# A change to a kernel

A Trainium2 kernel in raw Bass. Each change is traced through the code before it is run; then its result is given, and at the end why.

## The inputs

From the reference program:

~~~python
kernel_name = 'mk_cond_seq_d4_seqx_r2_d945b5'
~~~

The reference program's inputs, by name, type and shape:

~~~text
x: float32 [2, 2048, 512]
itok_B_0_15: int32 [2]
itok_B_34_63: int32 [2]
fside_Bx16xSxS_0: float32 [2, 16, 2048, 2048]
condB_theta: float32 [2]
condB_phi: float32 [2]
condB_safetyscore: float32 [2]
mask_Bx1xSxS_bk0: bool [2, 1, 2048, 2048]
L0_cond_down_W: float32 [128, 512]
L0_cond_down_b: float32 [128]
L0_cond_up_W: float32 [512, 128]
L0_cond_up_b: float32 [512]
L0_cond_expert_W: float32 [16, 128, 128]
L0_cond_expert_b: float32 [16, 128]
L0_cond_domain_emb: float32 [16, 128]
L0_cond_ln_gamma: float32 [512]
L0_cond_ln_beta: float32 [512]
L1_cond_W_ada: float32 [512, 1024]
L1_cond_b_ada: float32 [1024]
L1_cond_Wq: float32 [512, 512]
L1_cond_bq: float32 [512]
L1_cond_Wk: float32 [512, 512]
L1_cond_bk: float32 [512]
L1_cond_Wv: float32 [512, 512]
L1_cond_bv: float32 [512]
L1_cond_Wo: float32 [512, 512]
L1_cond_bo: float32 [512]
L1_cond_W1: float32 [512, 2048]
L1_cond_b1: float32 [2048]
L1_cond_W2: float32 [2048, 512]
L1_cond_b2: float32 [512]
L1_cond_g2: float32 [512]
L1_cond_beta2: float32 [512]
L3_cond_U: float32 [512, 32]
L3_cond_V: float32 [512, 32]
L3_cond_safety_bias: float32 [512]
L3_cond_gate_w1: float32 [128, 512]
L3_cond_gate_b1: float32 [128]
L3_cond_gate_w2: float32 [1, 128]
L3_cond_gate_b2: float32 [1]
L3_cond_resp_w: float32 [512, 32]
L3_cond_resp_b: float32 [512]
~~~

## The kernel

This version passes the check below. Parts that the changes do not touch are left out, as marked.

~~~python
import math
from contextlib import ExitStack
import numpy as np
import concourse.bass as bass
from concourse import mybir
F32 = mybir.dt.float32
F32R = mybir.dt.float32r
BF16 = mybir.dt.bfloat16
I32 = mybir.dt.int32
U8 = mybir.dt.uint8
ALU = mybir.AluOpType
ACT = mybir.ActivationFunctionType
AX = mybir.AxisListType
P = 128
D = 512
DC = D // P
HEADS = 16
HD = D // HEADS
# ... lines 19 to 23 left out
TOK = 512
TJ = TOK // P
# ... lines 26 to 29 left out
C_FREQ, C_IOTA, C_IDENT, C_STACK = 0, 2, 2 + EXPERTS, 2 + EXPERTS + P
C_COLS = C_STACK + 2 * HD
# ... lines 32 to 37 left out
def after(eng, sem, n):
    if not isinstance(n, int) or n > 0:
        eng.wait_ge(sem, n)
def shape_constants():
# ... lines 42 to 47 left out
    out[:, C_STACK:C_STACK + 2 * HD] = np.tile(np.eye(2 * HD, dtype=np.float32), (2, 1))
    return out
def rows(ap, n=P):
    return ap.rearrange("(a n) -> a n", a=1).broadcast_to([n, ap.shape[0]])
# ... lines 52 to 82 left out
def embed_stage(nc, net, em):
    B, S = net.B, net.S
    NB = S // TOK
    NT = B * NB
    MPR = B * S // P // NT
    STEPS = RANK // NT
    with ExitStack() as ctx:
# ... lines 90 to 99 left out
        x_t = sb("em_x_t", [P, DC, TOK])
        hid = sb("em_hid", [P, TOK])
        hid2 = sb("em_hid2", [P, TOK])
        rows_of = [sb(f"em_rows{i}", [P, TJ, D]) for i in range(2)]
        minus_half = sb("em_minus_half", [P, TJ])
        eps = sb("em_eps", [P, TJ])
        x1_t = [sb(f"em_x1_t{i}", [P, DC, TOK]) for i in range(2)]
        qk32 = sb("em_qk32", [P, 2, TOK])
# ... lines 108 to 110 left out
        qk_hi = sb("em_qk_hi", [P, 2, DC, TOK], F32R)
        qk_lo = sb("em_qk_lo", [P, 2, DC, TOK], F32R)
        v_out = sb("em_v_out", [P, HEADS, TJ, HD])
        mask_in = sb("em_mask_in", [P, MPR, S], U8)
        mask_out = sb("em_mask_out", [P, 2, S], BF16)
# ... lines 116 to 156 left out
        ps_u = [ctx.enter_context(nc.psum_tensor(f"em_ps_u{i}", [P, 512], F32)) for i in range(2)]
        ps_d = ctx.enter_context(nc.psum_tensor("em_ps_d", [P, 512], F32))
        s_x = sem("em_x_in_done")
        s_const = sem("em_consts_in")
        s_int = sem("em_ints_in")
        s_tab = sem("em_expert_tables_in")
        s_bada = sem("em_ada_bias_in")
        s_dn = sem("em_down_in")
        s_gsw = sem("em_gs_in")
        s_upw = sem("em_up_in")
        s_wada = sem("em_ada_weights_in")
        s_qw = sem("em_wq_in")
        s_kw = sem("em_wk_in")
        s_vw = sem("em_wv_in")
        s_su = sem("em_setup_steps")
        s_ang = sem("em_angles_ready")
        s_sin = sem("em_sines_ready")
        s_sig = sem("em_sigmoid_ready")
        s_silu = sem("em_silu_ready")
        s_expw = sem("em_expert_weights_ready")
        s_adr = sem("em_ada_rows_done")
        s_adrc = sem("em_ada_rows_taken")
        s_ada_st = sem("em_ada_stored")
        s_ada_in = net_sem("em_ada_rows_in")
        s_tr = sem("em_transposed")
        s_tev = sem("em_transposed_taken")
        s_down = sem("em_down_done")
        s_gelu = sem("em_gelu_ready")
        s_exp = sem("em_expert_done")
        s_hid2 = sem("em_expert_ready")
        s_up = sem("em_up_done")
        s_res = sem("em_res_ready")
        s_qk = sem("em_qk_done")
        s_qk32 = sem("em_qk_taken")
        s_split = sem("em_qk_split")
        s_v = sem("em_v_done")
        s_v_out = sem("em_v_ready")
        s_xup = sem("em_x_up_ready")
        s_mv = sem("em_moments")
        s_rs = sem("em_rstd_ready")
        s_cen = sem("em_centred")
        s_x0 = sem("em_affine_ready")
        s_nmr = sem("em_minus_mean_rstd_ready")
        s_u = sem("em_unit_rows_ready")
        s_adt = sem("em_ada_transposed")
        s_adc = sem("em_ada_columns_ready")
        s_link = sem("em_dve_steps")
# ... lines 204 to 209 stand in the diff
        s_mk = sem("em_masks_scaled")
        s_mk_st = [net_sem(f"em_masks_stored{i}") for i in range(2)]
        s_gsr = sem("em_gs_products_ready")
        s_dot = sem("em_gs_dots")
        s_n2 = sem("em_gs_squares")
        s_nrm = sem("em_gs_norms_ready")
        s_gst = sem("em_gs_dots_taken")
        s_gs = sem("em_gs_dve_steps")
        s_gpool = sem("em_gs_pool_steps")
        s_end = sem("em_end_done")
        s_end_out = sem("em_end_taken")
        def batch_of(n):
            return n // NB
        def chunk_x(n, c):
            return c if n == 0 else 4 + 8 * (n - 1) + c
        def chunk_x1(n, c):
            return 8 + 8 * n + c if n < NT - 1 else 4 + 8 * n + c
        block = ctx.enter_context(nc.Block())
        @block.sync
        def _(sp):
            xv = net.given["x"].rearrange("b (t j p) d -> (b t) p j d", j=TJ, p=P)
            uv = net.unit.rearrange("(t j p) d -> t p j d", j=TJ, p=P)
            vv = net.v.rearrange("(t p) (h x) -> t p h x", p=P, h=HEADS)
            mask_v = net.given["mask"].rearrange("b o (t j p) k -> (b o t) p j k", j=MPR, p=P)
            def load_attention_start():
                for i in range(2):
                    sp.wait_ge(s_u_st[i], 16 * NT // 2)
                sp.wait_ge(s_tr, chunk_x1(NT - 1, DC - 1) + 1)
# ... lines 238 to 244 stand in the diff
                for i in range(2):
                    sp.wait_ge(s_mk_st[i], 16 * (NT - 1) * MPR // 2)
                for u in range(net.at.early):
                    net.at.read_bias(sp, u, 0, 0, u)
                    net.at.read_mask(sp, u, u)
            given = net.given
            sp.dma_start(net.consts[:], given["shape_consts"]).then_inc(s_const, 16)
            sp.dma_start(x_in[:], xv[0]).then_inc(s_x, 16)
            sp.dma_start(down[:], given["down_WT"].rearrange("(c p) a -> p c a", p=P)).then_inc(s_dn, 16)
            sp.dma_start(down_b[:], given["down_b"].rearrange("(p a) -> p a", a=1)).then_inc(s_dn, 16)
            sp.dma_start(experts[:], given["expert_WT"].rearrange("e a o -> a e o")).then_inc(s_tab, 16)
            sp.dma_start(up[:], given["up_WT"]).then_inc(s_upw, 16)
            for m, w in enumerate((given["U"], given["V"])):
                sp.dma_start(gs[0][:, m, :, 0:RANK], w.rearrange("(c p) r -> p c r", p=P)).then_inc(s_gsw, 16)
            for to, a in ((up_b, "up_b"), (gamma, "ln_gamma"), (beta, "ln_beta")):
                sp.dma_start(to[:], rows(given[a])).then_inc(s_upw, 16)
            sp.dma_start(w_ada[:], given["W_ada"].rearrange("(c p) n -> p c n", p=P)).then_inc(s_wada, 16)
            sp.dma_start(wq[:], given["Wq"].rearrange("(c p) n -> p c n", p=P)).then_inc(s_qw, 16)
            for k, a in enumerate(("bq", "bk")):
                sp.dma_start(bqk[:, k, :], given[a]).then_inc(s_qw, 16)
            sp.dma_start(wk[:], given["Wk"].rearrange("(c p) n -> p c n", p=P)).then_inc(s_kw, 16)
            sp.dma_start(wv[:], given["Wv"].rearrange("(c p) n -> p c n", p=P)).then_inc(s_vw, 16)
            sp.dma_start(bv[:], rows(given["bv"])).then_inc(s_vw, 16)
            def spread_ada_rows():
                sp.wait_ge(s_adrc, 1)
                sp.dma_start(net.ada, ada_rows[:]).then_inc(s_ada_st, 16)
                sp.wait_ge(s_ada_st, 16)
                flat = net.ada.rearrange("(b k c) p -> b k (c p)", b=B, k=2)
                for b in range(B):
                    sp.dma_start(net.ada_scale[:, b, :], rows(flat[b, 0])).then_inc(s_ada_in, 16)
                    sp.dma_start(net.ada_shift[:, b, :], rows(flat[b, 1])).then_inc(s_ada_in, 16)
            for r in range(NT + 1):
                p = r - 1
                if r + 1 < NT:
                    sp.wait_ge(s_xup, 4 * r + 4)
                    sp.wait_ge(s_tr, chunk_x(r, DC - 1) + 1)
                    sp.dma_start(x_in[:], xv[r + 1]).then_inc(s_x, 16)
                if r >= 1:
                    after(sp, s_mk, MPR * p)
                    sp.dma_start(mask_in[:], mask_v[p]).then_inc(s_mk_in, 16)
                if r == 1:
                    spread_ada_rows()
# ... lines 287 to 297 stand in the diff
                            sp.wait_ge(s_mk, w + 1)
                            sp.dma_start(net.negm[w * P:(w + 1) * P, :], mask_out[:, i, :]).then_inc(s_mk_st[i], 16)
                    sp.wait_ge(s_v_out, 4 * p + 4)
                    sp.dma_start(vv[p], v_out[:].rearrange("p h j d -> p h (j d)")).then_inc(s_v_st, 16)
# ... lines 302 to 308 stand in the diff
        def _(pe):
            ident = net.consts[:, C_IDENT:C_IDENT + P]
            pe.wait_ge(s_const, 16)
            def to_columns(src, t, c):
                after(pe, s_tev, t - 1)
                for j in range(TJ):
                    last = pe.transpose(ps_t[t % 2][:, j * P:(j + 1) * P], src[:, j, c * P:(c + 1) * P], ident)
                last.then_inc(s_tr, 1)
            def x_columns(n, chunks):
                pe.wait_ge(s_x, 16 * (n + 1))
                for c in chunks:
                    to_columns(x_in, chunk_x(n, c), c)
            def x1_columns(n, chunks):
                pe.wait_ge(s_u, 4 * n + 4)
                for c in chunks:
                    to_columns(rows_of[n % 2], chunk_x1(n, c), c)
            def project(p, i):
                g = 12 * p + i
                if p == 0 and i in (0, 4, 8):
                    pe.wait_ge(*((s_qw, 3 * 16), (s_kw, 16), (s_vw, 2 * 16))[i // 4])
                if g == 0:
                    pe.wait_ge(s_adc, 1)
                elif g == 1:
                    pe.wait_ge(s_adrc, 1)
                elif g >= 3:
                    pp, ii = divmod(g - 3, 12)
                    if ii < 8:
                        pe.wait_ge(s_qk32, 8 * pp + ii + 1)
                    else:
                        pe.wait_ge(s_v_out, 4 * pp + ii - 8 + 1)
                cols = x1_t[p % 2]
                m, c = divmod(i, 4)
                for k in range(DC):
                    if i == 0:
                        pe.wait_ge(s_tev, chunk_x1(p, k) + 1)
                    if m < 2:
                        last = pe.matmul(ps_q[g % 3][:], (wq, wk)[m][:, k, c * P:(c + 1) * P], cols[:, k, :],
                                         start=(k == 0), stop=(k == DC - 1))
                    else:
                        last = pe.matmul(ps_q[g % 3][:], cols[:, k, c * P:(c + 1) * P], wv[:, k, :],
                                         start=(k == 0), stop=(k == DC - 1))
                last.then_inc(s_qk if m < 2 else s_v, 1)
            def down_project(n):
                after(pe, s_hid2, n)
                after(pe, s_gst, STEPS * n)
                if n == 0:
                    pe.wait_ge(s_dn, 2 * 16)
# ... lines 356 to 363 left out
            def up_project(n, parts):
# ... lines 365 to 367 left out
                for j in parts:
                    after(pe, s_res, 4 * n + j - 1)
# ... lines 370 to 474 left out
        def _(act):
# ... lines 476 to 482 left out
            for c in range(2 * DC):
                part = given["b_ada"][c * P:(c + 1) * P].rearrange("(p a) -> p a", a=1)
                act.dma_start(b_ada[:, c:c + 1], part).then_inc(s_bada, 16)
# ... lines 486 to 504 left out
            def take_qk(p, i):
# ... lines 506 to 510 left out
                after(act, s_split, 8 * p + i - 1)
                act.activation(qk32[:, i % 2, :], ps_q[g % 3][:], ACT.Identity,
                               bias=bqk[:, k, c:c + 1]).then_inc(s_qk32, 1)
            def unit_rows(n):
                act.wait_ge(s_nmr, n + 1)
                res = rows_of[n % 2]
# ... lines 517 to 519 left out
            def mask(p, j):
                w = MPR * p + j
                act.wait_ge(s_mk_in, 16 * (p + 1))
                after(act, s_mk_st[w % 2], 16 * (w // 2))
# ... lines 524 to 565 left out
                pool.tensor_tensor(gs_norm[:, 2:4], gs_norm[:, 2:4], gs_eps[:], ALU.add).then_inc(s_nrm, 1)
            def root(n, half):
                link = Chain(pool, s_plink, 4 + 2 * n + half)
                pool.wait_ge(s_mv, 2 * n + half + 1)
                link(pool.tensor_tensor(rstd[:, half, :], mv[:, half, :, 1], eps[:], ALU.add))
                pool.tensor_tensor(rstd[:, half, :], rstd[:, half, :], minus_half[:], ALU.pow).then_inc(s_rs, 1)
            for r in range(NT):
                gs_norms(r, 0)
                root(r, 0)
                gs_norms(r, 1)
                root(r, 1)
                gs_norms(r, 2)
                gs_norms(r, 3)
            for u in range(net.at.early):
                pool.wait_ge(net.at.s_bias[u], 16)
                pool.wait_ge(net.at.s_nm[u], 16)
                cols = net.at.tiles[u][:, 0:net.at.pool_columns]
                pool.tensor_tensor(cols, cols, net.at.negm[u][:, 0:net.at.pool_columns], ALU.add).then_inc(net.at.s_pool, 1)
        @block.vector
        def _(dve):
            v = nc.vector
            unscale = 1.0 / math.sqrt(HD)
            def gs_products(src, step):
                step(v.tensor_tensor(gs_prod[:], src[:], src[:, :, :, 0:1].broadcast_to([P, 2, DC, RANK + 1]), ALU.mult))
                v.tensor_reduce(gs_part[:], gs_prod[:].rearrange("p m c r -> p m r c"), AX.X, ALU.add).then_inc(s_gsr, 1)
            dots = ps_d[:, 0:2 * (RANK + 1)].rearrange("p (m r) -> p m r", m=2)
            def gs_squares(n, k):
                dve.wait_ge(s_dot, STEPS * n + k + 1)
                v.tensor_copy(gs_norm[:, 0:2].unsqueeze(2), dots[:, :, 0:1]).then_inc(s_n2, 1)
            def gs_project(n, k):
                i = STEPS * n + k
                src, to = gs[i % 2], gs[(i + 1) % 2]
                step = Chain(dve, s_gs, i * 6 + 3)
                dve.wait_ge(s_nrm, i + 1)
                step(v.reciprocal(gs_norm[:, 2:4], gs_norm[:, 2:4]))
                over = gs_norm[:, 2:4].unsqueeze(2)
                v.tensor_tensor(gs_coef[:], dots[:, :, 1:RANK + 1], over.broadcast_to([P, 2, RANK]),
                                ALU.mult).then_inc(s_gst, 1)
                step(v.tensor_tensor(gs_col[:], src[:, :, :, 0], over.broadcast_to([P, 2, DC]), ALU.mult))
                dve.wait_ge(s_gst, i + 1)
                step(v.tensor_copy(gsq[:, :, :, i:i + 1], gs_col[:].unsqueeze(3)))
                step(v.tensor_tensor(gs_proj[:], gs_col[:].unsqueeze(3).broadcast_to([P, 2, DC, RANK]),
                                     gs_coef[:].unsqueeze(2).broadcast_to([P, 2, DC, RANK]), ALU.mult))
                step(v.tensor_tensor(to[:, :, :, 0:RANK], src[:, :, :, 1:RANK + 1], gs_proj[:], ALU.subtract))
                gs_products(to, step)
            def split(p, i):
                k, c = divmod(i, 4)
# ... lines 613 to 619 stand in the diff
                v.scalar_tensor_tensor(qk_lo[:, k, c, :], frm, factor, qk_hi[:, k, c, :].bitcast(F32),
                                       ALU.mult, ALU.subtract).then_inc(s_split, 1)
            def residual(n, j):
                dve.wait_ge(s_up, 4 * n + j + 1)
                if j == 0:
                    dve.wait_ge(s_xup, 4 * n + 4)
                    if n >= 2:
                        dve.wait_ge(s_tr, chunk_x1(n - 2, DC - 1) + 1)
                        dve.wait_ge(s_u_st[n % 2], 16 * (n // 2))
                v.tensor_tensor(rows_of[n % 2][:, j, :], ps_u[j % 2][:], x_up[:, j, :], ALU.add).then_inc(s_res, 1)
            def add_up_bias(n, parts):
                for j in parts:
                    dve.wait_ge(s_x, 16 * (n + 1))
                    v.tensor_tensor(x_up[:, j, :], x_in[:, j, :], up_b[:], ALU.add).then_inc(s_xup, 1)
            def row_stats(n, half, j):
                dve.wait_ge(s_res if half == 0 else s_x0, 4 * n + j + 1)
                return v.bn_stats(stats[:, j, :], rows_of[n % 2][:, j, :])
            def moments(n, half, last):
                link = Chain(dve, s_link, 2 * n + half)
                link(last)
                v.memset(wait_cell[:], 0.0)
                for j in range(TJ):
                    last = v.bn_aggr(mv[:, half, j, :], stats[:, j, :])
                last.then_inc(s_mv, 1)
            def centred(n, j):
                if j == 0:
                    dve.wait_ge(s_mv, 2 * n + 1)
                v.scalar_tensor_tensor(rows_of[n % 2][:, j, :], rows_of[n % 2][:, j, :], mv[:, 0, j, 0:1], gamma[:], ALU.subtract,
                                       ALU.mult).then_inc(s_cen, 1)
            def affine(n, j):
                if j == 0:
                    dve.wait_ge(s_rs, 2 * n + 1)
                dve.wait_ge(s_cen, 4 * n + j + 1)
                v.scalar_tensor_tensor(rows_of[n % 2][:, j, :], rows_of[n % 2][:, j, :], rstd[:, 0, j:j + 1], beta[:], ALU.mult,
                                       ALU.add).then_inc(s_x0, 1)
            def minus_mean(n):
                dve.wait_ge(s_rs, 2 * n + 2)
                v.scalar_tensor_tensor(nmr[:], mv[:, 1, :, 0], -1.0, rstd[:, 1, :], ALU.mult, ALU.mult).then_inc(s_nmr, 1)
            def take_v(p, j):
                g = 12 * p + 8 + j
                dve.wait_ge(s_v, 4 * p + j + 1)
                if j == 0:
                    after(dve, s_v_st, 16 * p)
                if p == 0 and j == 0:
                    dve.wait_ge(s_vw, 2 * 16)
                v.tensor_tensor(v_out[:, :, j, :], ps_q[g % 3][:].rearrange("p (h d) -> p h d", d=HD),
                                bv[:].rearrange("p (h d) -> p h d", d=HD), ALU.add).then_inc(s_v_out, 1)
# ... lines 667 to 674 left out
            def angles():
# ... lines 676 to 690 left out
                for part in (TWO_PI_HI, TWO_PI_MID, TWO_PI_LO):
                    link(v.scalar_tensor_tensor(ang[:], turns[:], -part, ang[:], ALU.mult, ALU.add))
# ... lines 693 to 695 left out
            def expert_weights(b):
# ... lines 697 to 708 left out
                for k, (table, picked) in enumerate(((exp_bias, hotv), (exp_emb, hot))):
# ... lines 710 to 722 left out
            def take_ada():
# ... lines 724 to 727 left out
                for k in range(2):
                    link(v.tensor_tensor(by_kind[:, k], ps_q[0][:, k * DC * B:(k + 1) * DC * B].rearrange("p (c b) -> p c b", b=B),
                                         bias_of[:, k, :].unsqueeze(2).broadcast_to([P, DC, B]), ALU.add))
# ... lines 731 to 754 left out
            for r in range(NT + 1):
                p, front, back = r - 1, r < NT, r >= 1
                if front:
                    dve.wait_ge(s_exp, r + 1)
                    after(dve, s_up, 4 * r)
# ... lines 760 to 835 left out
                    gs_squares(r, 3)
                if r + 1 < NT:
                    add_up_bias(r + 1, range(TJ))
                if back:
                    take_v(p, 2)
                if front:
                    gs_project(r, 3)
                if r == 0:
                    take_ada_rows()
                    expert_weights(1)
                if back:
                    take_v(p, 3)
def attention_buffers(nc, net, ctx, place):
    S = net.S
    RING = 8
    SPAN = RING * P
    def sb(name, shape, dt=F32):
        return place.enter_context(nc.sbuf_tensor(name, shape, dt))
    def sem(name):
        return ctx.enter_context(nc.semaphore(name))
    at = Parts()
    at.early = 3
    at.pool_columns = S - 256
    at.k_st, at.q_st, at.v_sb, at.tiles, at.negm = [None] * 2, [None] * 2, [None] * 2, [None] * RING, [None] * RING
    def kqv(i):
        at.k_st[i] = sb(f"at_k_stack{i}", [P, S], F32R)
        at.q_st[i] = sb(f"at_q_stack{i}", [P, SPAN], F32R)
        at.v_sb[i] = sb(f"at_v{i}", [P, S // P, HD])
    kqv(0)
    at.negm[0] = sb("at_negmask0", [P, S], BF16)
    at.p_t = [sb(f"at_prob_t{i}", [P, 2, S // P, P]) for i in range(2)]
    at.tiles[0] = sb("at_tiles0", [P, S])
    for s in range(1, RING):
        at.tiles[s] = sb(f"at_tiles{s}", [P, S])
        at.negm[s] = sb(f"at_negmask{s}", [P, S], BF16)
    kqv(1)
    at.cx_sb = sb("at_ctx_parts", [P, P])
    at.cx_all = sb("at_ctx_rows", [P, RING, D])
    at.rmin = sb("at_rmin", [P, RING, 2])
    at.rsum = sb("at_rsum", [P, RING])
    at.rinv = sb("at_rinv", [P, 2])
    at.s_bias = [sem(f"at_bias_in{i}") for i in range(RING)]
    at.s_nm = [sem(f"at_negmask_in{i}") for i in range(RING)]
    at.s_kin = [sem(f"at_k_in{i}") for i in range(2)]
    at.s_qin = [sem(f"at_q_in{i}") for i in range(2)]
    at.s_vin = [sem(f"at_v_in{i}") for i in range(2)]
    at.s_pool = sem("at_bias_masked")
# ... lines 883 to 898 stand in the diff
    def read_mask(sp, s, w):
        sp.dma_start(at.negm[s][:], mask_v[w]).then_inc(at.s_nm[s], 16)
    at.read_bias, at.read_kq, at.read_v, at.read_mask = read_bias, read_kq, read_v, read_mask
    return at
def attention_stage(nc, net):
    B, S = net.B, net.S
    QB = S // P
    RING = 8
    PCOLS = S - 256
    HALF = S // 2
    SPAN = RING * P
    QH = S // SPAN
    NH = B * QH * HEADS
    NU = NH * RING
    NP = NU // 2
    KT = S // P
    CH = S // 512
    QUART = KT // 2
    TB = 3
    def place(u):
        n, s = divmod(u, RING)
        bq, h = divmod(n, HEADS)
        b, qh = divmod(bq, QH)
        return n, s, b, qh, h
    with ExitStack() as ctx:
        def sb(name, shape, dt=F32):
            return ctx.enter_context(nc.sbuf_tensor(name, shape, dt))
        def sem(name):
            return ctx.enter_context(nc.semaphore(name))
        tiles, k_st, q_st, v_sb, negm, p_t = net.at.tiles, net.at.k_st, net.at.q_st, net.at.v_sb, net.at.negm, net.at.p_t
        cx_sb, cx_all, rmin, rsum, rinv = net.at.cx_sb, net.at.cx_all, net.at.rmin, net.at.rsum, net.at.rinv
        ps_s = ctx.enter_context(nc.psum_tensor("at_ps_s", [P, S], F32))
        ps_p = [ctx.enter_context(nc.psum_tensor(f"at_ps_p{i}", [P, 512], F32)) for i in range(TB)]
        ps_c = ctx.enter_context(nc.psum_tensor("at_ps_c", [P, 512], F32))
        s_bias, s_nm, s_kin, s_qin = net.at.s_bias, net.at.s_nm, net.at.s_kin, net.at.s_qin
        s_vin, s_pool = net.at.s_vin, net.at.s_pool
        s_qk = sem("at_qk_done")
        s_sc = sem("at_scores_ready")
        s_exp = sem("at_exp_ready")
        s_pt = [sem(f"at_probs_transposed{i}") for i in range(TB)]
        s_pe = [sem(f"at_probs_t_ready{i}") for i in range(TB)]
        s_pv = sem("at_pv_done")
        s_cxs = sem("at_ctx_parts_ready")
        s_cxm = sem("at_ctx_summed")
        s_cxo = sem("at_ctx_ready")
        s_rv = sem("at_rinv_ready")
        s_st = [sem(f"at_ctx_stored{i}") for i in range(RING // 2)]
# ... lines 946 to 950 left out
        def _(sp):
# ... lines 952 to 960 left out
            def load_kq(n):
                _, _, b, qh, h = place(n * RING)
                i = n % 2
                after(sp, s_qk, 2 * RING * (n - 1))
                at.read_kq(sp, i, b, h, qh)
            def load_v(n):
                _, _, b, qh, h = place(n * RING)
                after(sp, s_pv, 4 * (n - 1))
# ... lines 969 to 973 left out
                    sp.wait_ge(s_qk, 2 * v + 2)
                at.read_mask(sp, w % RING, w)
            def load_ffn():
                for i in range(2):
                    sp.wait_ge(s_st[i], 16)
                    sp.wait_ge(s_st[i + 2], 16)
                sp.dma_start(net.cx[:], net.ctx.rearrange("(t j p) d -> t p j d", j=TJ, p=P)[0]).then_inc(net.s_cx, 16)
                sp.dma_start(net.res[:], net.unit.rearrange("(t j p) d -> t p j d", j=TJ, p=P)[0]).then_inc(net.s_x1, 16)
                sp.dma_start(net.b1[:], net.given["b1"]).then_inc(net.s_ffw, 16)
                for to, a in ((net.g2, "g2"), (net.beta2, "beta2")):
                    for c in range(DC):
                        part = net.given[a][c * P:(c + 1) * P].rearrange("(p a) -> p a", a=1)
                        sp.dma_start(to[:, c:c + 1], part).then_inc(net.s_ffw, 16)
                sp.wait_ge(s_qk, 2 * RING * (NH - 1))
                sp.dma_start(net.wo[:], net.given["Wo"].rearrange("(c p) n -> p c n", p=P)).then_inc(net.s_ffw, 16)
                for to, a in ((net.bo, "bo"), (net.b2, "b2")):
                    sp.dma_start(to[:], rows(net.given[a])).then_inc(net.s_ffw, 16)
            for u in range(at.early, RING):
                load_bias(u)
                load_mask(u)
            for stored, count in at.embed_stores:
                sp.wait_ge(stored, count)
            for n in range(NH):
                for s in range(RING):
                    ahead, si, _, _, hi = place(n * RING + s + 2)
                    if hi == HEADS - 1 and ahead + 1 < NH:
                        load_mask((ahead // HEADS + 1) * RING + si)
                    if n + 1 < NH:
                        load_bias((n + 1) * RING + s)
                        if s == 0:
                            load_kq(n + 1)
                        if s == 2:
                            load_v(n + 1)
            load_ffn()
        @block.gpsimd
        def _(pool):
            for u in range(net.at.early, NU):
                n, s, b, qh, h = place(u)
                pool.wait_ge(s_bias[s], 16 * (n + 1))
                if h == 0:
                    pool.wait_ge(s_nm[s], 16 * (n // HEADS + 1))
                pool.tensor_tensor(tiles[s][:, 0:PCOLS], tiles[s][:, 0:PCOLS], negm[s][:, 0:PCOLS],
                                   ALU.add).then_inc(s_pool, 1)
        @block.tensor
        def _(pe):
            ident = net.consts[:, C_IDENT:C_IDENT + P]
            stack = net.consts[:, C_STACK:C_STACK + 2 * HD]
# ... lines 1021 to 1028 stand in the diff
                    masked = (c + 1) * 512 > PCOLS
                    last = pe.matmul(out, q_st[n % 2][:, s * P:(s + 1) * P], k_st[n % 2][:, c * 512:(c + 1) * 512],
                                     start=True, stop=not masked)
                    if masked:
                        lo = max(PCOLS, c * 512)
                        if h == 0:
                            pe.wait_ge(s_nm[s], 16 * (n // HEADS + 1))
                        last = pe.matmul(ps_s[:, lo:(c + 1) * 512], net.ident_bf[:], negm[s][:, lo:(c + 1) * 512],
                                         start=False, stop=True)
                last.then_inc(s_qk, 1)
            def transposes(u, chunks):
                s = u % RING
                for c in chunks:
                    if c == 0:
                        pe.wait_ge(s_exp, u + 1)
                    k, i = bank(u, c)
                    after(pe, s_pe[k], i)
                    for y in range(4):
                        t = 4 * c + y
                        last = pe.transpose(ps_p[k][:, y * P:(y + 1) * P], tiles[s][:, t * P:(t + 1) * P], ident)
                    last.then_inc(s_pt[k], 1)
            def pv(pr):
                n = pr * 2 // RING
                after(pe, s_cxo, pr)
                if pr % 4 == 0:
                    pe.wait_ge(s_vin[n % 2], 16 * (n // 2 + 1))
                for u in (2 * pr, 2 * pr + 1):
                    for c in range(CH):
                        k, i = bank(u, c)
                        pe.wait_ge(s_pe[k], i + 1)
                for i in range(QUART):
                    for g in range(4):
                        half, j = divmod(g, 2)
                        t = half * QUART + i
                        last = pe.matmul(ps_c[g * HD:(g + 1) * HD, 0:P], v_sb[n % 2][:, t, :], p_t[pr % 2][:, j, t, :],
                                         start=(i == 0), stop=(i == QUART - 1))
                last.then_inc(s_pv, 1)
            def parts_sum(pr):
                pe.wait_ge(s_cxs, pr + 1)
                pe.matmul(ps_c[:, P:P + 2 * HD], cx_sb[:], stack, start=True, stop=True).then_inc(s_cxm, 1)
            for u in range(2):
                qk(u, 0)
                qk(u, 1)
            for p in range(NP + 2):
                u = 2 * p
                if u + 2 < NU:
                    qk(u + 2, 0)
# ... lines 1076 to 1090 left out
        def _(act):
# ... lines 1092 to 1097 left out
            def take(u, c):
                k, i = bank(u, c)
                pr, j = divmod(u, 2)
                after(act, s_pv, pr - 1)
# ... lines 1102 to 1104 left out
            def store(pr):
                if (pr // 4) % HEADS == HEADS - 1:
                    act.wait_ge(s_cxo, pr + 1)
                    of = slice(2 * (pr % 4), 2 * (pr % 4) + 2)
# ... lines 1109 to 1127 left out
        def _(dve):
# ... lines 1129 to 1140 left out
            def take(u, c):
                k, i = bank(u, c)
                pr, j = divmod(u, 2)
                after(dve, s_pv, pr - 1)
# ... lines 1145 to 1147 left out
            def context(pr):
# ... lines 1149 to 1151 left out
                after(dve, s_st[s // 2], 16 * (n // HEADS))
                dve.wait_ge(s_rv, pr + 1)
                v.tensor_tensor(cx_all[:, s:s + 2, h * HD:(h + 1) * HD],
                                ps_c[:, P:P + 2 * HD].rearrange("p (j d) -> p j d", j=2),
                                rinv[:].unsqueeze(2).broadcast_to([P, 2, HD]), ALU.mult).then_inc(s_cxo, 1)
# ... lines 1157 to 1179 left out
def ffn_stage(nc, net):
    B, S = net.B, net.S
    NB = S // TOK
    NT = B * NB
    GH = D // 4
    with ExitStack() as ctx:
# ... lines 1186 to 1195 left out
        t2 = sb("ff_cols", [P, DC, TOK])
        hn = sb("ff_norm", [P, TJ, D])
        hn_t = sb("ff_norm_t", [P, DC, TOK])
        hid = sb("ff_hid", [P, FC, TOK])
# ... lines 1200 to 1285 left out
        def _(sp):
# ... lines 1287 to 1332 left out
            for k, j in enumerate(order(LAST)):
# ... lines 1334 to 1469 left out
        def _(act):
# ... lines 1471 to 1478 left out
            def take_x3(z):
                for c in range(DC):
                    act.wait_ge(s_xt, 4 * z + c + 1)
                    if c == 0:
                        act.wait_ge(s_wo, 4 * min(z + 2, NT))
                        after(act, s_f, z)
# ... lines 1485 to 1496 left out
            for n in range(NT + 1):
                p, z = n - 1, n - 2
                if n >= 1:
                    for c in range(DC):
                        act.wait_ge(s_ht, 4 * p + c + 1)
                        after(act, s_w1, FC * p)
# ... lines 1503 to 1527 left out
        def _(pool):
# ... lines 1529 to 1532 left out
            for n in range(NT + 1):
                p = n - 1
                if n >= 1:
                    pool.wait_ge(s_res, 4 * p + 4)
                    for j in range(TJ):
                        after(pool, s_x3, 4 * (p - 1) + j + 1 if p >= 1 else 0)
# ... lines 1539 to 1554 left out
        def _(dve):
# ... lines 1556 to 1560 left out
            def prepare():
# ... lines 1562 to 1566 left out
                low = slice(RANK, 2 * RANK)
# ... lines 1568 to 1579 left out
            def normalize(n, j):
                dve.wait_ge(s_rs, 4 * n + j + 1)
                if j == 0:
                    after(dve, s_ht, 4 * n)
# ... lines 1584 to 1605 left out
            def gate(b):
# ... lines 1607 to 1609 left out
                glink(v.tensor_scalar(h1[:], ps_t[0][:, 0:1], 1.0 / S, gb1[:, 0:1], ALU.mult, ALU.add))
# ... lines 1611 to 1614 left out
            def finish(t, banks):
# ... lines 1616 to 1620 left out
                dve.wait_ge(s_str, b + 1)
                for k, j in enumerate(order(t)):
                    dve.wait_ge(s_r, 4 * t + k + 1)
                    v.scalar_tensor_tensor(kept(t, j), banks[j][:], strength[:, b:b + 1], kept(t, j), ALU.mult,
                                           ALU.add).then_inc(s_y, 1)
            for n in range(NT + 1):
                p, o = n - 1, out_tile(n)
                if n < NT:
                    for j in range(TJ):
                        residual(n, j)
                        moments(n, j)
                        if j >= 1:
                            normalize(n, j - 1)
                    normalize(n, TJ - 1)
                if n == 0:
                    prepare()
                if n == GATE0:
                    pool_columns(0)
                    gate(0)
                    scale_gate(0)
                if o is not None:
                    finish(o, ps_t)
                if n >= 1:
                    for j in range(TJ):
                        rotate(p, j)
            pool_columns(1)
            gate(1)
            scale_gate(1)
            for t in range(NB, NT):
                finish(t, (ps_m, ps_t)[(t - NB) % 2])
def build_program(nc, t, out):
    B, S = t["x"].shape[0], t["x"].shape[1]
    def scratch(name, shape, dt=F32):
        return nc.dram_tensor(name, shape, dt, kind="Internal").ap()
    with ExitStack() as ctx:
        def sb(name, shape, dt=F32):
            return ctx.enter_context(nc.sbuf_tensor(name, shape, dt))
        net = Parts()
        net.B = B
        net.S = S
        net.out = out
        net.given = t
        net.unit = scratch("unit_rows", [B * S, D])
        net.v = scratch("v", [B * S // TJ, TJ * D])
        net.ada = scratch("ada", [4 * D * B // (2 * P), P])
        net.negm = scratch("negm", [B * S, S], BF16)
        net.ctx = scratch("ctx", [B * S, D])
# ... lines 1668 to 1675 stand in the diff
        net.rot_s = sb("rot_s", [P, B, D])
        net.ada_scale = sb("ada_scale", [P, B, D])
        net.ada_shift = sb("ada_shift", [P, B, D])
        net.exp_w = sb("exp_w", [P, B, P])
        net.exp_bias = sb("exp_bias", [P, B])
        net.basis = sb("basis", [P, DC, RANK])
        net.ctx_stack = ctx
        with ExitStack() as place:
            net.at = attention_buffers(nc, net, ctx, place)
            net.b1 = place.enter_context(nc.sbuf_tensor("ff_b1", [P, FC], F32))
            net.g2 = place.enter_context(nc.sbuf_tensor("ff_g2_columns", [P, DC], F32))
            net.beta2 = place.enter_context(nc.sbuf_tensor("ff_beta2_columns", [P, DC], F32))
            net.cx = place.enter_context(nc.sbuf_tensor("ff_ctx", [P, TJ, D], F32))
            net.res = place.enter_context(nc.sbuf_tensor("ff_res", [P, TJ, D], F32))
        with ExitStack() as embed_ctx:
            em = embed_weights(nc, embed_ctx)
            embed_stage(nc, net, em)
        net.wo = sb("ff_wo", [P, DC, D])
        net.bo = sb("ff_bo", [P, D])
        net.b2 = sb("ff_b2", [P, D])
        net.s_cx = ctx.enter_context(nc.semaphore("ff_ctx_in"))
        net.s_x1 = ctx.enter_context(nc.semaphore("ff_x1_in"))
        net.s_ffw = ctx.enter_context(nc.semaphore("ff_weights_in"))
        net.n_ffw = 4 + 2 * DC
        attention_stage(nc, net)
        ffn_stage(nc, net)
def layout(inputs):
    a = {k: np.asarray(v) for k, v in inputs.items()}
    def flip(m):
        return np.ascontiguousarray(m.T)
    def columns(v):
        return flip(v.reshape(-1, P))
    return {
        "x": a["x"], "domain": a["itok_B_0_15"], "t_step": a["itok_B_34_63"],
        "bias": a["fside_Bx16xSxS_0"], "theta": a["condB_theta"], "phi": a["condB_phi"],
        "safety": a["condB_safetyscore"], "mask": a["mask_Bx1xSxS_bk0"],
        "down_WT": flip(a["L0_cond_down_W"]), "down_b": a["L0_cond_down_b"],
        "up_WT": flip(a["L0_cond_up_W"]), "up_b": a["L0_cond_up_b"],
        "expert_WT": np.ascontiguousarray(a["L0_cond_expert_W"].transpose(0, 2, 1)),
        "expert_bT": flip(a["L0_cond_expert_b"]), "domain_embT": flip(a["L0_cond_domain_emb"]),
        "ln_gamma": a["L0_cond_ln_gamma"], "ln_beta": a["L0_cond_ln_beta"],
        "W_ada": a["L1_cond_W_ada"], "b_ada": a["L1_cond_b_ada"],
        "Wq": a["L1_cond_Wq"], "bq": columns(a["L1_cond_bq"]), "Wk": a["L1_cond_Wk"], "bk": columns(a["L1_cond_bk"]),
        "Wv": a["L1_cond_Wv"], "bv": a["L1_cond_bv"], "Wo": a["L1_cond_Wo"], "bo": a["L1_cond_bo"],
        "W1": a["L1_cond_W1"], "b1": columns(a["L1_cond_b1"]), "W2": a["L1_cond_W2"], "b2": a["L1_cond_b2"],
        "g2": a["L1_cond_g2"], "beta2": a["L1_cond_beta2"],
        "U": a["L3_cond_U"], "V": a["L3_cond_V"], "safety_bias": a["L3_cond_safety_bias"],
# ... lines 1723 to 1739 left out
~~~

## The check

Each version is built for the chip and then run in the instruction-level simulator with its race detector on. The run must end, and the outputs must be finite and agree with the reference within bounds. A version can fail by a data race, a semaphore race, a deadlock, NaN or inf, wrong values, a read of memory that it has not written, or a refusal by the build. The simulator fills memory that was never written with NaN and refuses most reads of bytes that still belong to an earlier tile.

## Change 1, to the kernel above

~~~diff
--- before.py
+++ after.py
@@ -204,6 +204,7 @@
         s_plink = sem("em_pool_steps")
         s_split_link = sem("em_split_steps")
         s_u_st = [net_sem(f"em_unit_rows_stored{i}") for i in range(2)]
+        QK_STORES = (2 * 16, 2 * DC * 16)
         s_qk_st = [net_sem(f"em_{a}_stored") for a in "qk"]
         s_v_st = net_sem("em_v_stored")
         s_mk_in = sem("em_masks_in")
@@ -238,7 +239,7 @@
                 sp.wait_ge(s_x0, 4 * NT)
                 sp.wait_ge(s_xup, 4 * NT)
                 for k in range(2):
-                    sp.wait_ge(s_qk_st[k], 32 * (NT - 1))
+                    sp.wait_ge(s_qk_st[k], QK_STORES[k] * (NT - 1))
                 net.at.read_kq(sp, 0, 0, 0, 0)
                 sp.wait_ge(s_v_st, 16 * (NT - 1))
                 net.at.read_v(sp, 0, 0, 0)
@@ -287,11 +288,16 @@
                 if r == NT:
                     load_attention_start()
                 if r >= 1:
-                    for k, (hi, lo) in enumerate(((net.q_hi, net.q_lo), (net.k_hi, net.k_lo))):
+                    for k in range(2):
                         sp.wait_ge(s_split, 8 * p + 4 * k + 4)
-                        for to, frm in ((hi, qk_hi), (lo, qk_lo)):
-                            tv = to.rearrange("(c p) (t n) -> t p c n", p=P, n=TOK)
-                            sp.dma_start(tv[p], frm[:, k].bitcast(F32)).then_inc(s_qk_st[k], 16)
+                        for z, frm in enumerate((qk_hi, qk_lo)):
+                            if k == 0:
+                                tv = (net.q_hi, net.q_lo)[z].rearrange("(c p) (t n) -> t p c n", p=P, n=TOK)
+                                sp.dma_start(tv[p], frm[:, k].bitcast(F32)).then_inc(s_qk_st[k], 16)
+                            else:
+                                tv = net.k.rearrange("(c h) z d (t n) -> t z c h d n", h=P // HD, n=TOK)
+                                for c in range(DC):
+                                    sp.dma_start(tv[p, z, c], frm[:, k, c].bitcast(F32)).then_inc(s_qk_st[k], 16)
                         sp.wait_ge(s_mk, MPR * p + 2 * k + 1)
                         for i in range(2):
                             w = MPR * p + 2 * k + i
@@ -302,7 +308,7 @@
                 if r < NT:
                     sp.wait_ge(s_u, 4 * r + 4)
                     sp.dma_start(uv[r], rows_of[r % 2][:]).then_inc(s_u_st[r % 2], 16)
-            net.at.embed_stores = [(x, 16 * NT // 2) for x in s_u_st] + [(x, 32 * NT) for x in s_qk_st]
+            net.at.embed_stores = [(x, 16 * NT // 2) for x in s_u_st] + [(x, n * NT) for x, n in zip(s_qk_st, QK_STORES)]
             net.at.embed_stores += [(s_ada_in, 2 * B * 16)]
             net.at.embed_stores += [(s_v_st, 16 * NT)] + [(x, 16 * NT * MPR // 2) for x in s_mk_st]
         @block.tensor
@@ -613,7 +619,7 @@
                 slink = Chain(dve, s_split_link, 8 * p + i)
                 dve.wait_ge(s_qk32, 8 * p + i + 1)
                 if c == 0:
-                    after(dve, s_qk_st[k], 32 * p)
+                    after(dve, s_qk_st[k], QK_STORES[k] * p)
                 frm = qk32[:, i % 2, :]
                 factor = unscale if k == 0 else 1.0
                 slink(v.tensor_scalar(qk_hi[:, k, c, :], frm, factor, None, ALU.mult))
@@ -883,16 +889,17 @@
     B, QH = net.B, S // SPAN
     bias_v = net.given["bias"].rearrange("b h (t p) k -> b h t p k", p=P)
     mask_v = net.negm.rearrange("(t p) k -> t p k", p=P)
-    kv = [a.rearrange("(h d) (b s) -> h b d s", d=HD, s=S) for a in (net.k_hi, net.k_lo)]
+    kv = net.k.rearrange("h z d (b s) -> h b (z d) s", s=S)
     qv = [a.rearrange("(h d) (b q s) -> h b q d s", d=HD, q=QH, s=SPAN) for a in (net.q_hi, net.q_lo)]
     vv = net.v.rearrange("(b t p) (h x) -> b h p t x", b=B, p=P, h=HEADS)
     def read_bias(sp, s, b, h, t):
         sp.dma_start(at.tiles[s][:], bias_v[b, h, t]).then_inc(at.s_bias[s], 16)
     def read_kq(sp, i, b, h, q):
-        for part in range(4):
-            rows_of = slice(part * HD, (part + 1) * HD)
-            sp.dma_start(at.k_st[i][rows_of].bitcast(F32), kv[part // 2][h, b]).then_inc(at.s_kin[i], 16)
-            sp.dma_start(at.q_st[i][rows_of].bitcast(F32), qv[part % 2][h, b, q]).then_inc(at.s_qin[i], 16)
+        k2 = kv[h, b].unsqueeze(0).broadcast_to([2, 2 * HD, S])
+        sp.dma_start(at.k_st[i][:].bitcast(F32), k2).then_inc(at.s_kin[i], 16)
+        for z in range(2):
+            q2 = qv[z][h, b, q].unsqueeze(0).broadcast_to([2, HD, SPAN])
+            sp.dma_start(at.q_st[i][z * 2 * HD:(z + 1) * 2 * HD].bitcast(F32), q2).then_inc(at.s_qin[i], 16)
     def read_v(sp, i, b, h):
         to = at.v_sb[i][:].rearrange("p (t j) d -> p t (j d)", j=TJ)
         sp.dma_start(to, vv[b, h]).then_inc(at.s_vin[i], 16)
@@ -1021,8 +1028,8 @@
             def qk(u, a):
                 n, s, b, qh, h = place(u)
                 if s == 0 and a == 0:
-                    pe.wait_ge(s_kin[n % 2], 64 * (n // 2 + 1))
-                    pe.wait_ge(s_qin[n % 2], 64 * (n // 2 + 1))
+                    pe.wait_ge(s_kin[n % 2], 16 * (n // 2 + 1))
+                    pe.wait_ge(s_qin[n % 2], 32 * (n // 2 + 1))
                 after(pe, s_sc, 2 * (u - 1) + a + 1)
                 for c in range(a * CH // 2, (a + 1) * CH // 2):
                     out = ps_s[:, c * 512:(c + 1) * 512]
@@ -1668,8 +1675,7 @@
         net.x3 = scratch("x3", [B * S, D])
         net.q_hi = scratch("q_hi", [D, B * S])
         net.q_lo = scratch("q_lo", [D, B * S])
-        net.k_hi = scratch("k_hi", [D, B * S])
-        net.k_lo = scratch("k_lo", [D, B * S])
+        net.k = scratch("k_hi_lo", [D // HD, 2, HD, B * S])
         net.consts = sb("consts", [P, C_COLS])
         net.ident_bf = sb("ident_bf", [P, P], BF16)
         net.rot_c = sb("rot_c", [P, B, D])
~~~

### Trace

1. The hunks in diff order.
   - Hunk 1 adds `QK_STORES = (2 * 16, 2 * DC * 16)`, which is (32, 128) with DC = 4.
   - Hunk 2 scales the wait on `s_qk_st[k]` in `load_attention_start`.
   - Hunk 3 keeps the q stores at two DMAs per tile and makes the k stores eight, into `net.k`.
   - Hunk 4 scales the counts in `net.at.embed_stores`.
   - Hunk 5 scales the `split` wait on `s_qk_st[k]`.
   - Hunk 6 makes `kv` one view and rewrites `read_kq`: one DMA for k, two for q.
   - Hunk 7 changes the PE waits from 64 and 64 to 16 and 32.
   - Hunk 8 replaces DRAM `k_hi` and `k_lo` by `k_hi_lo` of [16, 2, 32, B*S].

2. Sizes. `ps_s` is [P, S] fp32, next to three `ps_p` banks and one `ps_c` bank. Eight banks exist, so S is at most 2048. `SPAN` is 1024, and `expert_weights(1)` indicates at least two batches. With S = 2048 and B = 2, NB = 4, NT = 8, QH = 2 and NH = 64. These values serve the hand runs; the count formulas below hold for any NT.

3. Do the k stores put each channel where the reader looks? `net.k.rearrange("(c h) z d (t n) -> t z c h d n", h=P // HD, n=TOK)` has h = 4, so 16 heads split into c = 4 by h = 4. `tv[p, z, c]` is [4, 32, 512], with strides 64·B·S, B·S and 1. The source `frm[:, k, c]` is [128, 512], and its partition q is channel c*128 + q. In row-major order partition q goes to h = q // 32, d = q % 32. For c = 1, q = 40 that is head 5, d = 8, which is channel 168 = 5*32 + 8. The old view `(h d)` gave the same head and d. For c = 3, q = 127 it is head 15, d = 31. Placement is right if a DMA pairs the two sides in element order.

4. May the two sides have different shapes, [4, 32, 512] against [128, 512]? Element counts agree: 65,536 each. The SBUF side keeps its partitions in dim 0, so the rule of the Trainium skill's SBUF page about later partition steps is not broken. The DMA page computes the engine count from "both of those dim sizes", describes a leading zero-stride broadcast of c copies as a slow but working form, and reports DRAM-to-DRAM DMAs with the sides' dims split differently. The chip therefore accepts such a pair. Whether the builder's `dma_start` compares shapes is not printed, and the other printed DMAs happen to match shapes, so a risk remains here that no line closes.

5. Engines and descriptors for these forms. Outer sizes 4 and 128 give k = 4 engines. With 128 runs of 2 KiB, each engine has about 32 descriptors plus completion, far below 65,535. For k2 the outer sizes 2 and 128 give two engines, with about 64 rows of 8 KiB each. For q2, 2 and 64 also give two. This costs time only: the page says the semaphore still reaches 16 for any k.

6. Does `kv` read what was written? `rearrange("h z d (b s) -> h b (z d) s", s=S)` merges z (stride 32·B·S) with d (stride B·S, count 32). The merge is exact. `kv[h, b]` is [64, S]: rows 0–31 are hi and 32–63 are lo, because `enumerate((qk_hi, qk_lo))` gives z = 0 to hi. Column t*512 + n of the store is b*2048 + s of the read: tile 5 starts at column 2560, which is b = 1, s = 512.

7. Do k and q rows still pair into all four products? Formerly k partitions held hi, hi, lo, lo and q held hi, lo, hi, lo. Now k2, [2, 64, S], fills `k_st` with hi, lo, hi, lo. The q loop fills 0–63 with hi, hi for z = 0 and 64–127 with lo, lo for z = 1. The products are hi·hi, hi·lo, lo·hi and lo·lo, each once. All 128 partitions are written: `q_st` slices are 0:64 and 64:128, so no row is left unwritten.

8. Broadcast legality. `unsqueeze(0).broadcast_to([2, 64, S])` repeats a source only; the DMA page forbids repeating a destination element and allows a repeating source. `bitcast(F32)` on `k_st`, `q_st` and `frm[:, k, c]` makes both sides fp32, so SP issues no casting DMA.

9. Producer counts on `s_qk_st[1]`. Tile p issues 2·4 DMAs of 16, or 128. Trip r = 1 (p = 0) waits for `s_split` ≥ 8 before them. `split` at p = 1, i = 4 waits for 128, p = 4 for 512, p = 7 for 896. Can increments of a later tile meet that wait early? Tile p's k stores need `s_split` ≥ 8p + 8, which comes after that very wait. Exactly 128·p have been issued, so the full count means every earlier store has landed. For k = 0 the same holds with 32·p.

10. `load_attention_start` runs at r = NT = 8, before that trip's stores. Tiles 0–6 have been issued: 896 on k and 224 on q, equal to `QK_STORES[k] * (NT - 1)`. The following `read_kq(sp, 0, 0, 0, 0)` reads batch 0, tiles 0–3. Tile 7's later k stores write columns 3584–4095, in batch 1, so the regions are disjoint.

11. Final counts: `zip(s_qk_st, QK_STORES)` gives 32·8 = 256 and 128·8 = 1024, equal to everything issued. The attention SP waits for them before its n loop issues `load_kq(1)` and the rest. Batch 1's k is therefore complete before any read.

12. Ring counts for `s_kin` and `s_qin`. Load n adds 16 and 32. PE waits at n = 0: 16, 32; n = 1 uses the other pair: 16, 32; n = 2: 32, 64; n = 63: 16·32 = 512 and 32·32 = 1024. Could load n + 2 fill an older wait? `load_kq(n)` waits for `s_qk` ≥ 16(n − 1), meaning head n − 2 in that slot has finished its matmuls and therefore passed its waits. Each wait names all bytes of its head, so no semaphore race appears.

13. Does `load_kq` overwrite slots in use? The same wait closes it: for n = 2, `s_qk` ≥ 16 covers all 16 increments of head 0. The first write into space shared with embed buffers still follows the unchanged waits on `s_u_st`, `s_tr`, `s_x0` and `s_xup`. Its footprint is the same two tensors.

14. Names: `QK_STORES` is defined before the closures in `embed_stage`; `net.k` is set before `attention_buffers` and `embed_stage`. No printed line still reads `k_hi` or `k_lo`. The lines left out cannot be checked.

15. Weighing: addresses, pairing of products and every count agree. The riskiest new access is the k2 broadcast load in `read_kq`. Its content is closed by `kv = net.k.rearrange("h z d (b s) -> h b (z d) s", s=S)` and its timing by the `QK_STORES[k] * (NT - 1)` wait. The remaining risk is a builder refusal over unequal DMA shapes. The forecast is a pass.

Verdict before the run: it passes the check (chance of passing: 73 in 100).

### Result

The version failed with a data race.

~~~text
RaceCondition: Single-core race (core 0)
WRITE(at_tiles5) without proper synchronization with prior op READ(em_qk_hi) that updates em_k_stored to 912, but this WRITE only waited on em_k_stored >= 896. Both are SDMA packets (numbered per (queue, engine) ring, over the whole run, in the order their producers registered them): prior is packets on HWDGE queue of SP (qSPDynamicHW) engines 0,1,2,3 (#165 on engine 0); current is packets on HWDGE queue of SP (qSPDynamicHW) engines 0,1,2,3,4,5,6,7,8,9,10,11,12,13,14,15 (#180 on engine 0): the two DMAs spray these bytes over their engines differently (or the simulator does not know which engin [cut]
Prior Instruction I-326 :  SP DMACopy wait:S[em_qk_split]>=64 out=[dt.float32@k_hi_lo_set+3584:[[262144, 4], [4096, 32], [1, 512]]] in=[dt.float32@em_qk_hi_set+2048:[[4096, 128], [1, 1], [1, 512]]] queue=qSPDynamicHW mode=Copy oob_is_err=True cce_op=AluOpType.bypass single_packet=False ant_dge_precooked=False  update:S[em_k_stored]+=16
Current Instruction I-3898 :  SP DMACopy out=[dt.float32@at_tiles5_set:[[2048, 128], [1, 2048]]] in=[dt.float32@in_bias_set+1310720:[[2048, 128], [1, 2048]]] queue=qSPDynamicHW mode=Copy oob_is_err=True cce_op=AluOpType.bypass single_packet=False ant_dge_precooked=True  update:S[at_bias_in5]+=16
~~~

## Trying a fix

The message, cut in its engine note, sets the load of `at_tiles5` against a read of `em_qk_hi` by the store that brings `em_k_stored` to 912. That is tile 7's first k store (128·7 + 16, column 3584). SP's last wait on that semaphore is 896, in `load_attention_start`. `load_bias(5)` comes before the `at.embed_stores` waits. The old [128, 4, 512] store likely used the load's 16-engine split, so each ring put the load's write after the store's read. `tv[p, z, c]`, with outer size 4, sprays over engines 0 to 3, the load over 0 to 15, and nothing orders different engines. The repair needs count 1024 before those loads. Moving the whole wait loop up covers every k store and the mask loads too; the four-way head split rules out the old spray.

~~~diff
--- before.py
+++ after.py
@@ -996,9 +996,9 @@
                 for to, a in ((net.bo, "bo"), (net.b2, "b2")):
                     sp.dma_start(to[:], rows(net.given[a])).then_inc(net.s_ffw, 16)
+            for stored, count in at.embed_stores:
+                sp.wait_ge(stored, count)
             for u in range(at.early, RING):
                 load_bias(u)
                 load_mask(u)
-            for stored, count in at.embed_stores:
-                sp.wait_ge(stored, count)
             for n in range(NH):
                 for s in range(RING):
~~~

The k stores of all tiles total 1024, so that wait covers every read of `em_qk_hi` and `em_qk_lo` before tiles 3 to 7 are loaded. Every awaited DMA is already issued and none depends on attention work, so no deadlock follows. The earliest loads stay ahead of the wait, but they precede the reported one and raised no message. What remains is a hidden fault in the broadcast loads or their values; a pass is likely. Chance of passing: 87 in 100.

The patched version passed the check.

The pass confirms that waiting before loads 3 to 7 cures the race. It adds more order than needed: only the k count was missing, yet SP also waits for the q, v, unit, ada and mask stores before those loads. The forecast's "covers every read of `em_qk_hi` and `em_qk_lo`" is too wide for 1024, as q reads count to 256 on the other semaphore, which the moved loop also awaits. The engine split of the old store was inferred; no chip run was made.

## Why change 1 failed

Within one queue of one DMA engine, a later packet's write comes after an earlier packet's read; the Trainium skill's DMA page says that nothing orders DMAs across engines. Before the change the semaphore wait was just as loose, and only ring order protected these loads: store and load both had an outer size of 128, which by the page's rule for the engine count spreads both over the same 16 engines. On a chip the failing version could store bias values as k; not run.

The trace in hindsight. Step 5 went wrong. It found the 4-engine store and closed it with "This costs time only", never asking which later DMA leaned on the old 16-engine spray for its order.

Step 13 holds for the k and q loads but was too narrow: "Its footprint is the same two tensors" left the bias and mask loads out. Step 10 tested DRAM columns but not the SBUF source of the last stores. Step 11 trusted the final counts without noting that `load_bias(u)` for u = 3 to 7 precedes that wait loop. Step 15 then called the k2 load in `read_kq` the riskiest new access and left only a builder refusal open.

The printed code showed the gap: the early wait stops at `NT - 1`, the last tile's stores follow it, and `place` closes before the embed buffers are made, so the spaces may overlap. The shape refusal feared in step 4 did not occur. The patched version keeps the new k layout and the broadcast loads and passes, which bears out steps 3, 6, 7 and 12.

To carry over. When a change to a DMA's outer dimension moves its bytes to other engines, look for later DMAs on the same queue that overwrite the SBUF bytes it reads without waiting for its full count. Ring order puts a later write after an earlier read only while each byte stays on the same engine, and it puts no later DMA's read or write of those bytes after an earlier write.
